# A change to a kernel

A Trainium2 kernel in raw Bass. Each change is traced through the code before it is run; then its result is given, and at the end why.

## The inputs

From the reference program:

~~~python
kernel_name = 'mk_seq_postln_d1_jaxref_r8_47a452'
~~~

The reference program's inputs, by name, type and shape:

~~~text
L0_attn_x: float32 [2, 512, 256]
L0_attn_Wq: float32 [256, 256]
L0_attn_Wk: float32 [256, 256]
L0_attn_Wv: float32 [256, 256]
L0_attn_Wg1: float32 [256, 16]
L0_attn_Wg2: float32 [16, 256]
L0_attn_bg2: float32 [256]
L0_attn_Wgate: float32 [256, 256]
L0_attn_norm_w: float32 [16]
L0_attn_Wo: float32 [256, 256]
L0_ffn_gate_w: float32 [64, 256]
L0_ffn_gate_up_proj: float32 [64, 256, 192]
L0_ffn_down_proj: float32 [64, 96, 256]
L0_ffn_shared_gate_w: float32 [192, 256]
L0_ffn_shared_up_w: float32 [192, 256]
L0_ffn_shared_down_w: float32 [256, 192]
~~~

## The kernel

This version passes the check below. Parts that the changes do not touch are left out, as marked.

~~~python
from contextlib import ExitStack
import numpy as np
import concourse.bass as bass
import concourse.mybir as mybir
F32 = mybir.dt.float32
U32 = mybir.dt.uint32
I32 = mybir.dt.int32
ALU = mybir.AluOpType
ACT = mybir.ActivationFunctionType
AX = mybir.AxisListType
P = 128
B, L, HID = 2, 512, 256
T = B * L
NT = T // P
TPB = L // P
KC = HID // P
H, D = 16, 16
C = 64
LOWR = 16
GLN = 16.0
EPS = 1e-5
E, K, CAP = 64, 6, 64
I = 96
SI = 192
SM = SI // I
NP = E // 2
ROW = HID + 3 * K
WCOL, ICOL, DCOL = HID, HID + K, HID + 2 * K
NOWHERE = 8192
RING = 12
GXR = 6
HEAD, TAIL = 4, 6
RING_FIRST, RING_END = HEAD - 2, NP - TAIL + 1
FIRST = RING_FIRST + RING
EXTRA = NP - RING_END
C_ID, C_BLK, C_TRI, C_ONE, C_CAUS, C_SCAN, C_EI, C_D, C_ECOL, C_PAR, C_EPS, C_END = np.cumsum(
# ... lines 37 to 53 left out
def alive(m, n):
    return not isinstance(m, int) or 0 <= m < n
def weight_place(p):
    return p if p < FIRST else RING_FIRST + (p - RING_FIRST) % RING if p < RING_END else p - RING_END + FIRST
def first(m):
    return isinstance(m, int) and m == 0
def build(nc, consts, x, Wq, Wk, Wv, Wg1, Wg2, bg2, Wgate, norm_w, Wo, gate_w, gup, down, sg_w, su_w, sd_w, out):
    slots = nc.dram_tensor("slot_rows", [E * CAP, ROW], F32, kind="Internal").ap()
    parts = nc.dram_tensor("choice_rows", [T * K, HID], F32, kind="Internal").ap()
    x_rows = x.rearrange("b (t p) h -> (b t) p h", p=P)
    out_rows = out.rearrange("b (t p) h -> (b t) p h", p=P)
    with ExitStack() as ctx:
        def sb(name, shape, dt=F32):
            return ctx.enter_context(nc.sbuf_tensor(name, shape, dt))
        def ps(name, shape):
            return ctx.enter_context(nc.psum_tensor(name, shape, F32))
        def sem(name):
            return ctx.enter_context(nc.semaphore(name))
        def views(region, *shapes):
            at, out = 0, []
            for shape in shapes:
                n, axes = int(np.prod(shape)), "abc"[:len(shape)]
                v = region[:, at:at + n]
                if len(shape) > 1:
                    v = v.rearrange(f"p ({' '.join(axes)}) -> p {' '.join(axes)}", **dict(zip(axes, shape)))
                out.append(v)
                at += n
            return out
        cst = sb("cst", [P, C_END])
        ident, blk, tri, ones = (cst[:, a:a + P] for a in (C_ID, C_BLK, C_TRI, C_ONE))
        caus = cst[:, C_CAUS:C_CAUS + C].bitcast(I32)
        scan_keep = cst[:, C_SCAN:C_SCAN + KC * P]
# ... lines 86 to 116 left out
        EQ = sb("EQ", [P, KC * P])
        EK = sb("EK", [P, KC * P])
# ... lines 119 to 131 left out
        on = sb("on", [P, HID])
# ... lines 133 to 165 left out
        gxT = Sst[:, 0:2, :]
        sg = Sst[:, 2, 0:2 * I].rearrange("p (a n) -> p a n", a=2)
        hid = Sst[:, 3, 0:2 * I].rearrange("p (a n) -> p a n", a=2)
        hidT = Sst[0:I, 4, :].rearrange("p (a t) -> p a t", a=2)
        junk = sb("junk", [P, K])
        wsel = sb("wsel", [P, GXR])
        dsel = sb("dsel", [P, GXR])
        dest = [sb(f"dest{b}", [P, 1], U32) for b in range(GXR)]
        eo = [soft[:, b // 2, b % 2 * HID:(b % 2 + 1) * HID] for b in range(GXR)]
        sh_g = [sb(f"sh_g{b}", [I, SM, P]) for b in range(2)]
        sh_h = [sb(f"sh_h{b}", [I, SM, P]) for b in range(2)]
        base = x1_all
        cin = [wgu_r[:, 2 * m:2 * m + 2, :, :].rearrange("p a b n -> p (a b n)") for m in range(NT)]
        half_sum = [x1T_all[:, b * K // 2:(b + 1) * K // 2, :].rearrange("p a n -> p (a n)") for b in range(2)]
        bnf = sb("bnf", [P, 6])
        mvf = sb("mvf", [P, 2])
        vf_ln = sb("vf_ln", [P, 1])
        rstdf = sb("rstdf", [P, 1])
        res = [Sst[:, m, :] for m in range(NT)]
        tA, tB, QK, VO, PX, X7 = (ps(n, [P, 512]) for n in ("tA", "tB", "QK", "VO", "PX", "X7"))
        SC = ps("SC", [P, 4, 4 * C])
        SCb = SC[:, :, :].rearrange("p (b u) n -> p b (u n)", b=2)
        OG = VO
        XTb, GUb, DNb = (tA, tB), (QK, VO), (PX, X7)
        HTb = (SC[:, 0, :], SC[:, 2, :])
        SHb = (QK, tB)
        SDb = CSb = (SC[:, 0, :], SC[:, 2, :])
        s = {}
        for n in ("ident cst w_low w_val w_gate w_qk w_out raw nw xall fill zero pre prefilled wo_ready low1 "
                  "rawT rawE xTp xT lowp low Vp V zp qk absd expd lnd gk Dc ex ab kh qh kbd khTp Kt sc am fc Pp T0 T1 U "
                  "og sq sigm qbd ms msl rs sgt on of oTp oT Wop y mv vs vl rst x1 x1Tp x1T x1c x1Tc lgp lg mx ix nmx es idx oh "
                  "sel wr cum acc pm pos sf slot xrow rec "
                  "xtp xt gu sig hid hTp hT dn ev wd dsel dest "
                  "sgp sil shh sdp base hsum csp bnf mvf vfl rsf res").split():
            s[n] = sem("s_" + n)
        d_xin = [sem(f"d_xin{b}") for b in range(2)]
        d_scat = [sem(f"d_scat{b}") for b in range(2)]
        d_w = [sem(f"d_w{k}") for k in range(FIRST + EXTRA)]
        d_gx = [sem(f"d_gx{k}") for k in range(GXR)]
        d_put = [sem(f"d_put{k}") for k in range(GXR)]
        d_cin = [sem(f"d_cin{m}") for m in range(NT)]
        d_out = sem("d_out")
        EARLY = range(0, 5)
        LATE = range(5, NT)
        NRAW = 4 * 16
        def half(m, par, per):
            return (m + (1 if par else 2)) * (per // 2)
        def run_tiles(eng, body):
            for i in range(-2, 2):
                body(i, i % 2)
            with eng.Fori(1, NT // 2 - 1) as h:
                body(h * 2, 0)
                body(h * 2 + 1, 1)
            for i in range(NT - 2, NT + 2):
                body(i, i % 2)
        def run_pairs(eng, body):
            for k in range(HEAD):
                body(k, k, 0)
            with eng.Fori(0, (NP + 2 - HEAD - TAIL) // RING) as h:
                for k in range(HEAD, HEAD + RING):
                    body(h * RING + k, k, h)
            for p in range(NP + 2 - TAIL, NP + 2):
                body(p, p, 0)
        def run_shared(eng, body, tiles):
            for m in range(tiles.start, tiles.stop + 1):
                body(m, m < tiles.stop, m > tiles.start)
        def slot_loads(k, h):
            return h * (16 * RING // GXR) + (k // GXR + 1) * 16
        def put_done(k, h):
            return h * (16 * RING // GXR) + (k // GXR + 2) * 16
        def weight_loads(k, h):
            return h * 32 + ((k - RING_FIRST) // RING + 1) * 32 if RING_FIRST <= k < RING_END else 32
        block = ctx.enter_context(nc.Block())
        @block.sync
        def _(sp):
            def load_x(m, par):
                sp.dma_start(x_in[par][:, :], x_rows[m]).then_inc(d_xin[par], 16)
            def load_weight(t, w, n):
                sp.dma_start(t[:, :, :], w.rearrange("(c p) n -> p c n", p=P)).then_inc(s[n], 16)
            sp.dma_start(ident, consts[:, C_ID:C_ID + P]).then_inc(s["ident"], 16)
            load_x(0, 0)
            load_weight(wg1, Wg1, "w_low")
# ... lines 248 to 264 left out
                sp.dma_start(nw_col[h * D:(h + 1) * D, :], norm_w.rearrange("(d a) -> d a", a=1)).then_inc(s["nw"], 16)
            sp.wait_ge(s["xTp"], 2)
            load_x(3, 1)
            sp.wait_ge(s["fill"], 2)
            sp.dma_start(slots.rearrange("(p a) n -> p a n", p=P),
                          filler[:, 0:1, :].to_broadcast([P, E * CAP // P, ROW])).then_inc(s["prefilled"], 16)
            def load_weights(q):
                at = weight_place(q)
                sp.dma_start(wgu_r[:, at, :, :], gup[2 * q:2 * q + 2].rearrange("e (c p) n -> p (e c) n", p=P))\
                    .then_inc(d_w[at], 16)
                sp.dma_start(wdn_r[0:I, at, :, :], down[2 * q:2 * q + 2].rearrange("e p n -> p e n")).then_inc(d_w[at], 16)
            def load_slots(p):
                sp.dma_start(gx[:, p % GXR, :], slots[p * P:(p + 1) * P]).then_inc(d_gx[p % GXR], 16)
            for m in range(4, NT + 3):
                if m < NT:
                    sp.wait_ge(s["xTp"], m - 1)
                    load_x(m, m % 2)
                else:
                    sp.wait_ge(s["y"], m - 5)
                for q in range(2 * m - 8, 2 * m - 6):
                    load_weights(q)
            sp.wait_ge(s["og"], NT)
            for q in range(RING_END, NP):
                load_weights(q)
            for par in range(2):
                sp.wait_ge(d_scat[par], half(NT - 2 + par, par, K * 16))
            for p in range(GXR):
                load_slots(p)
            q = FIRST
            for p in range(GXR, NP):
                sp.wait_ge(s["xtp"], p - GXR + 1)
                sp.wait_ge(s["dsel"], p - GXR + 1)
                load_slots(p)
                if q < RING_END and p >= FIRST - 3 + (q - FIRST) * 3 // 2:
                    sp.wait_ge(s["dn"], q - RING + 1)
                    load_weights(q)
                    q += 1
            for k in range(GXR):
                sp.wait_ge(d_put[k], 16 * (1 + len(range(k, NP, GXR))))
            for m in range(NT):
                sp.dma_start(cin[m], parts[m * P * K:(m + 1) * P * K].rearrange("(p k) h -> p (k h)", k=K))\
                    .then_inc(d_cin[m], 16)
            for m in range(NT):
                sp.wait_ge(s["res"], m + 1)
                sp.dma_start(out_rows[m], res[m]).then_inc(d_out, 16)
            sp.wait_ge(d_out, 16 * NT)
        @block.gpsimd
        def _(pool):
            pool.memset(low[:, :], 1.0).then_inc(s["low1"], 1)
            pool.memset(filler[:, :, :], 0.0).then_inc(s["fill"], 1)
            pool.wait_ge(s["fill"], 1)
            pool.memset(filler[:, :, ICOL:ICOL + K], -1.0).then_inc(s["fill"], 1)
            pool.memset(zeros[:, :], 0.0).then_inc(s["zero"], 1)
            for b in range(2):
                pool.memset(Vbd[b][:, :, :], 0.0).then_inc(s["pre"], 1)
                pool.memset(Vz[b][:, :, :], 0.0).then_inc(s["pre"], 1)
            pool.memset(Qbd[:, :, :, :], 0.0).then_inc(s["pre"], 1)
            pool.memset(Am[:, :, :, :], 0.0).then_inc(s["pre"], 1)
            pool.memset(fb[1][:, :], 1.0).then_inc(s["pre"], 1)
            pool.memset(sel_acc[:, :], 0.0).then_inc(s["pre"], 1)
            for b in range(B):
                pool.memset(Sst[:, b * (TPB + 1), :], 0.0).then_inc(s["pre"], 1)
            def fill_choice_rows():
                pool.wait_ge(s["zero"], 1)
                pool.wait_ge(s["prefilled"], 16)
                for k in range(GXR):
                    a, b = k * T // P // GXR, (k + 1) * T // P // GXR
                    pool.dma_start(parts.rearrange("(p a) n -> p a n", p=P)[:, a * K:b * K, :].rearrange("p (a b) n -> p a (b n)", b=3),
                                   zeros[:, :].unsqueeze(1).to_broadcast([P, (b - a) * K // 3, 3 * HID])).then_inc(d_put[k], 16)
            def coefficients(m, par):
                pool.wait_ge(s["ab"], m + 1)
                if alive(m - 2, NT):
                    pool.wait_ge(s["T1"], m - 1)
                pool.nop(nofuse=True)
                for c in range(2):
                    a = fa[par][:, :].rearrange("p (g c) -> p c g", c=2)[:, c, :]
                    b = (fb[par] if c else fb[1 - par])[:, :].rearrange("p (g c) -> p c g", c=2)[:, 1 - c, :]
                    pool.tensor_tensor(fc[par][:, c, :], a, b, ALU.mult).then_inc(s["fc"], 1)
            def dispatch(m, par):
                pool.wait_ge(s["xrow"], m + 1)
                pool.wait_ge(s["wr"], m + 1)
                pool.wait_ge(s["slot"], m + 1)
                pool.nop(nofuse=True)
                for k in range(K):
                    pool.indirect_dma_start(slots, bass.IndirectOffsetOnAxis(ap=slot_u[par][:, k:k + 1], axis=0),
                                            rows[par][:, :], None, bounds_check=last_slot,
                                            oob_is_err=False).then_inc(d_scat[par], 16)
            def tile_step(i, par):
                if alive(i + 1, NT):
                    coefficients(i + 1, 1 - par)
                if first(i):
                    fill_choice_rows()
                if alive(i - 2, NT):
                    dispatch(i - 2, par)
# ... lines 359 to 362 left out
            def put(p, k, h):
                if k >= 2:
                    q = (k - 2) % GXR
                    pool.wait_ge(s["dest"], p - 1)
                    pool.wait_ge(s["ev"], p - 1)
                    pool.nop(nofuse=True)
                    pool.indirect_dma_start(parts, bass.IndirectOffsetOnAxis(ap=dest[q][:, :], axis=0),
                                            eo[q][:, :], None, bounds_check=last_part, oob_is_err=False)\
                        .then_inc(d_put[q], 16)
            run_pairs(pool, put)
        @block.tensor
        def _(pe):
            def mm(o, a, b, start, stop=True):
                return pe.matmul(o, a, b, start=start, stop=stop, skip_group_check=True)
            def t_weights():
                pe.wait_ge(s["raw"], NRAW)
                for c in range(KC):
                    pe.transpose(SCb[:, 0, c * E:(c + 1) * E], raw_g[:, c * P:(c + 1) * P], ident[0:E, 0:E])
                for n, bank in enumerate((SCb[:, 1, :], PX)):
                    for c in range(KC):
                        for m in range(SM):
                            pe.transpose(bank[:, c * SI + m * I:c * SI + (m + 1) * I],
                                         raw_s[n][:, m, c * P:(c + 1) * P], ident[0:I, 0:I])
                for m in range(SM):
                    for c in range(KC):
                        last = pe.transpose(X7[0:I, m * HID + c * P:m * HID + (c + 1) * P],
                                            raw_d[:, c, m * I:(m + 1) * I], ident)
                last.then_inc(s["rawT"], 1)
            def t_x(m, par):
                if first(m):
                    pe.wait_ge(s["ident"], 16)
                pe.wait_ge(d_xin[par], half(m, par, 16))
                if alive(m - 3, NT):
                    pe.wait_ge(s["y"], m - 2)
                for c in range(KC):
                    last = pe.transpose(tA[:, c * P:(c + 1) * P], x_in[par][:, c * P:(c + 1) * P], ident)
                last.then_inc(s["xTp"], 1)
            def t_k(m, par):
                pe.wait_ge(s["kh"], m + 1)
                pe.wait_ge(s["qh"], m + 1)
                for c in range(KC):
                    last = pe.transpose(QK[:, c * P:(c + 1) * P], Kh[:, c, :], ident)
                last.then_inc(s["khTp"], 1)
            def scores(m, par):
                pe.wait_ge(s["kbd"], m + 1)
                pe.wait_ge(s["qbd"], m + 1)
                if first(m):
                    pe.wait_ge(s["rawE"], 4)
                if alive(m - 1, NT):
                    pe.wait_ge(s["am"], m)
                for u in range(KC * 2):
                    last = mm(SC[:, u, :], Kbd[:, u, :, :].rearrange("p a s -> p (a s)"),
                              Qbd[:, u, :, :].rearrange("p j s -> p (j s)"), True)
                last.then_inc(s["sc"], 1)
            def t_o(m, par):
                pe.wait_ge(s["of"], m + 1)
                if alive(m + 2, NT):
                    pe.wait_ge(s["xT"], m + 3)
                for c in range(KC):
                    last = pe.transpose(tA[:, 256 + c * P:256 + (c + 1) * P], of[:, c * P:(c + 1) * P], ident)
                last.then_inc(s["oTp"], 1)
            def low_rank(m, par):
                pe.wait_ge(s["xT"], m + 1)
                if first(m):
                    pe.wait_ge(s["w_low"], 16)
                if alive(m - 1, NT):
                    pe.wait_ge(s["kh"], m)
                    pe.wait_ge(s["qh"], m)
                for c in range(KC):
                    last = mm(QK[0:LOWR, HID:HID + P], wg1[:, c, :], xT[:, c, :], c == 0, c == KC - 1)
                last.then_inc(s["lowp"], 1)
            def values(m, par):
                if first(m):
                    pe.wait_ge(s["w_val"], 16)
                if alive(m - 2, NT):
                    pe.wait_ge(s["on"], m - 1)
                for a in range(2):
                    for c in range(KC):
                        last = mm(VO[:, a * HID:(a + 1) * HID], xTd[:, 2 * c + a, :, :].rearrange("p h t -> p (h t)"),
                                  wv[:, c, :], c == 0, c == KC - 1)
                last.then_inc(s["Vp"], 1)
            def output_gate(m, par):
                if alive(m - 1, NT):
                    pe.wait_ge(s["sgt"], m)
                if first(m):
                    pe.wait_ge(s["w_gate"], 3 * 16)
                for c in range(KC):
                    mm(tB[:, HID:2 * HID], xT[:, c, :], wg[:, c, :], c == 0, c == KC - 1)
            def decay_in(m, par):
                pe.wait_ge(s["low"], m + 1)
                for g in range(KC):
                    last = mm(tB[:, g * P:(g + 1) * P], wg2[:, g * P:(g + 1) * P], low[:, :], False)
                last.then_inc(s["zp"], 1)
            def queries_keys(m, par):
                if first(m):
                    pe.wait_ge(s["w_qk"], 2 * 16)
                else:
                    pe.wait_ge(s["Kt"], m)
                for w, o in ((wq, 0), (wk, HID)):
                    for g in range(KC):
                        for c in range(KC):
                            last = mm(QK[:, o + g * P:o + (g + 1) * P], w[:, c, g * P:(g + 1) * P],
                                      xT[:, c, :], c == 0, c == KC - 1)
                last.then_inc(s["qk"], 1)
            def out_proj(m, par):
                pe.wait_ge(s["oT"], m + 1)
                if first(m):
                    pe.wait_ge(s["wo_ready"], 2)
                for c in range(KC):
                    last = mm(tA[:, 0:HID], oT[:, c, :], wo[:, c, :], c == 0, c == KC - 1)
                last.then_inc(s["Wop"], 1)
            def state(m, par):
                pe.wait_ge(s["Kt"], m + 1)
                pe.wait_ge(s["V"], m + 1)
                if alive(m - 1, NT):
                    pe.wait_ge(s["U"], 2 * m)
                if alive(m - 3, NT):
                    pe.wait_ge(s["pm"], m - 2)
                for g in range(KC):
                    last = mm(PX[:, g * HID:(g + 1) * HID].rearrange("p (c n) -> p c n", c=2), Kt[:, g * P:(g + 1) * P],
                              Vz[par][:, :, g * P:(g + 1) * P], True)
                last.then_inc(s["Pp"], 1)
            def t_x1(m, par):
                pe.wait_ge(s["x1"], m + 1)
                for c in range(KC):
                    last = pe.transpose(X7[:, c * P:(c + 1) * P], x1s[par][:, c * P:(c + 1) * P], ident)
                last.then_inc(s["x1Tp"], 1)
            def count(m, par):
                pe.wait_ge(s["sel"], m + 1)
                if alive(m - 1, NT):
                    pe.wait_ge(s["acc"], m)
                    pe.wait_ge(s["pm"], m)
                if alive(m + 2, NT):
                    pe.wait_ge(s["U"], 2 * m + 6)
                mm(PX[:, 0:E], tri, sel[:, :], True, False)
                mm(PX[:, 0:E], ones, sel_acc[:, :], False).then_inc(s["cum"], 1)
            def attend(m, par):
                if alive(m + 1, NT):
                    pe.wait_ge(s["V"], m + 2)
                pe.wait_ge(s["am"], m + 1)
                for c in range(2):
                    for u in range(P // D):
                        g, j = u // 4, u % 4
                        mm(OG[c * C:(c + 1) * C, u * 32:(u + 1) * 32], Am[:, 2 * g + c, j, :],
                           Vbd[par][:, 8 * c + u, :], u == 0, False)
            def attend_state(m, par):
                for c in range(2):
                    pe.wait_ge(s[f"T{c}"], m + 1)
                    for g in range(KC):
                        last = mm(OG[c * C:(c + 1) * C, g * P:(g + 1) * P], Qh[par][:, g, c * C:(c + 1) * C],
                                  Tst[c][:, g, :], False)
                last.then_inc(s["og"], 1)
            def logits(m, par):
                pe.wait_ge(s["x1T"], m + 1)
                if alive(m - 1, NT):
                    pe.wait_ge(s["lg"], m)
                for c in range(KC):
                    last = mm(X7[:, HID:HID + E], x1T[:, c, :], gwT[:, c, :], c == 0, c == KC - 1)
                last.then_inc(s["lgp"], 1)
            def shared_in(m, halves):
                par = m % 2
                if 0 in halves:
# ... lines 525 to 529 left out
                    elif m == LATE.start:
                        pe.wait_ge(s["hT"], NP)
                        pe.wait_ge(s["xt"], NP)
                    if m >= 2:
                        pe.wait_ge(s["shh"], m - 1)
                for a in halves:
                    for n in range(2):
                        for c in range(KC):
                            last = mm(SHb[par][0:I, (2 * a + n) * P:(2 * a + n + 1) * P], sT[n][:, c, a * I:(a + 1) * I],
                                      x1T_all[:, m, c * P:(c + 1) * P], c == 0, c == KC - 1)
                if SM - 1 in halves:
                    last.then_inc(s["sgp"], 1)
            def shared_step(m, gate_up, down_prev):
# ... lines 543 to 545 left out
                if down_prev:
# ... lines 547 to 549 left out
                    if m >= 3:
                        pe.wait_ge(s["base"], m - 2)
                    for a in range(SM):
                        last = mm(SDb[1 - par], sh_h[1 - par][:, a, :], sdT[:, a, :], a == 0, a == SM - 1)
                    last.then_inc(s["sdp"], 1)
            def tile_step(i, par):
# ... lines 556 to 600 left out
            for m in range(EARLY.start + 1, EARLY.stop + 1):
                shared_step(m, 1 < m < EARLY.stop, True)
            def pair_step(p, k, h):
                if alive(p, NP):
                    pe.wait_ge(d_gx[k % GXR], slot_loads(k, h))
                    if alive(p - 2, NP):
                        pe.wait_ge(s["xt"], p - 1)
                    elif p == 1:
                        pe.wait_ge(s["shh"], EARLY.stop)
                    for c in range(KC):
                        last = pe.transpose(XTb[k % 2][:, c * P:(c + 1) * P], gx[:, k % GXR, c * P:(c + 1) * P], ident)
                    last.then_inc(s["xtp"], 1)
                if alive(p - 2, NP):
                    if k == 2:
                        pe.wait_ge(s["base"], EARLY.stop)
                    pe.wait_ge(s["hid"], p - 1)
                    pe.transpose(HTb[k % 2][0:I, 0:P], hid[:, k % 2, :], ident).then_inc(s["hTp"], 1)
                if alive(p - 1, NP):
                    q, r = (k - 1) % 2, weight_place(k - 1)
                    pe.wait_ge(d_w[r], weight_loads(k - 1, h))
                    pe.wait_ge(s["xt"], p)
                    if alive(p - 3, NP):
                        pe.wait_ge(s["hid"], p - 2)
                    for c in range(KC):
                        for e in range(2):
                            last = mm(GUb[q][e * CAP:(e + 1) * CAP, 0:2 * I], gxT[:, q, c * P + e * CAP:c * P + (e + 1) * CAP],
                                      wgu_r[:, r, 2 * e + c, :], c == 0, c == KC - 1)
                    last.then_inc(s["gu"], 1)
                if alive(p - 2, NP):
                    q, r = k % 2, weight_place(k - 2)
                    pe.wait_ge(s["hT"], p - 1)
                    if alive(p - 4, NP):
                        pe.wait_ge(s["ev"], p - 3)
                    for e in range(2):
                        last = mm(DNb[q][e * CAP:(e + 1) * CAP, 0:HID], hidT[:, q, e * CAP:(e + 1) * CAP],
                                  wdn_r[0:I, r, e, :], True)
                    last.then_inc(s["dn"], 1)
            run_pairs(pe, pair_step)
            run_shared(pe, shared_step, LATE)
            for m in range(NT):
                pe.wait_ge(s["hsum"], m + 1)
                if m >= 2:
                    pe.wait_ge(s["res"], m - 1)
                else:
                    pe.wait_ge(s["base"], NT)
                for k in range(K // 2):
                    mm(CSb[m % 2], ident, half_sum[m % 2][:, k * HID:(k + 1) * HID], k == 0, False)
                mm(CSb[m % 2], ident, base[:, m, :], False).then_inc(s["csp"], 1)
        @block.scalar
        def _(act):
            act.preload_act_table_set("natural_log_exp_and_others")
            def copy(o, i):
                return act.activation(o, i, ACT.Copy)
            def gate_in(m, par):
                act.wait_ge(s["og"], m + 1)
                act.activation(sq[:, :], OG[:, 0:HID], ACT.Square).then_inc(s["sq"], 1)
            def rms(m, par):
                act.wait_ge(s["ms"], m + 1)
                act.activation(ms_ln[:, :], ms[:, :], ACT.Ln, bias=eps_col, scale=1.0 / D).then_inc(s["msl"], 1)
                act.wait_ge(s["msl"], m + 1)
                act.activation(rs[:, :], ms_ln[:, :], ACT.Exp, scale=-0.5).then_inc(s["rs"], 1)
            def ev_x(m, par):
                act.wait_ge(s["xTp"], m + 1)
                copy(xT[:, :, :].rearrange("p c t -> p (c t)"), tA[:, 0:256])
                copy(xTd[:, :, :, :], tA[:, 0:256].rearrange("p (u t) -> p u t", t=C).unsqueeze(2)
                     .to_broadcast([P, KC * 2, 2, C])).then_inc(s["xT"], 1)
            def ev_k(m, par):
                act.wait_ge(s["khTp"], m + 1)
                copy(Kt[:, :], QK[:, 0:HID]).then_inc(s["Kt"], 1)
            def ev_o(m, par):
                act.wait_ge(s["oTp"], m + 1)
                copy(oT[:, :, :].rearrange("p c t -> p (c t)"), tA[:, 256:512]).then_inc(s["oT"], 1)
            def ev_low(m, par):
                act.wait_ge(s["lowp"], m + 1)
                if first(m):
                    act.wait_ge(s["low1"], 1)
                copy(low[0:LOWR, :], QK[0:LOWR, HID:HID + P]).then_inc(s["low"], 1)
            def ev_v(m, par):
                act.wait_ge(s["Vp"], m + 1)
                v = VO[:, :].rearrange("p (u n) -> p u n", n=2 * D)
                for h in range(2):
                    copy(Vbd[par][h * C:(h + 1) * C, :, h * D:(h + 1) * D], v[h * C:(h + 1) * C, :, h * D:(h + 1) * D])
                for c in range(2):
                    last = copy(Vz[par][c * C:(c + 1) * C, c, :], VO[c * C:(c + 1) * C, c * HID:(c + 1) * HID])
                last.then_inc(s["V"], 1)
            def soft(m, par):
                act.wait_ge(s["zp"], m + 1)
                act.activation(z_abs[:, :], tB[:, :], ACT.Abs).then_inc(s["absd"], 1)
                act.wait_ge(s["absd"], m + 1)
                act.activation(z_exp[:, :], z_abs[:, :], ACT.Exp, scale=-1.0).then_inc(s["expd"], 1)
                act.wait_ge(s["expd"], m + 1)
                if alive(m - 1, NT):
                    act.wait_ge(s["gk"], m)
                if first(m):
                    act.wait_ge(s["cst"], 16)
                act.activation(z_ln[:, :], z_exp[:, :], ACT.Ln, bias=ones[:, 0:1]).then_inc(s["lnd"], 1)
            def ln_std(m, par):
                act.wait_ge(s["mv"], m + 1)
                act.activation(dev2[:, :], y[:, :], ACT.Square, bias=nmean[:, :], accum_out=vsum[:, :]).then_inc(s["vs"], 1)
                act.wait_ge(s["vs"], m + 1)
                act.activation(v_ln[:, :], vsum[:, :], ACT.Ln, bias=eps_col, scale=1.0 / HID).then_inc(s["vl"], 1)
                act.wait_ge(s["vl"], m + 1)
                act.activation(rstd[:, :], v_ln[:, :], ACT.Exp, scale=-0.5).then_inc(s["rst"], 1)
# ... lines 704 to 716 left out
            def ev_x1(m, par):
                act.wait_ge(s["x1Tp"], m + 1)
                if alive(m - 1, NT):
                    act.wait_ge(s["x1Tc"], m)
                copy(x1T[:, :, :].rearrange("p c t -> p (c t)"), X7[:, 0:256]).then_inc(s["x1T"], 1)
            def keep_x1(m, par):
                act.wait_ge(s["x1"], m + 1)
                act.nop(nofuse=True)
                copy(x1_all[:, bass.ds(m, 1), :].rearrange("p a h -> p (a h)"), x1s[par][:, :]).then_inc(s["x1c"], 1)
            def keep_x1T(m, par):
                act.wait_ge(s["x1T"], m + 1)
                act.nop(nofuse=True)
                copy(x1T_all[:, bass.ds(m, 1), :].rearrange("p a h -> p (a h)"),
                     x1T[:, :, :].rearrange("p c t -> p (c t)")).then_inc(s["x1Tc"], 1)
            def fill_rows(m, par):
                act.wait_ge(s["x1c"], m + 1)
                if alive(m - 2, NT):
                    act.wait_ge(d_scat[par], half(m - 2, par, K * 16))
                act.nop(nofuse=True)
                copy(rows[par][:, 0:HID], x1_all[:, bass.ds(m, 1), :].rearrange("p a h -> p (a h)")).then_inc(s["xrow"], 1)
            def ev_logits(m, par):
                act.wait_ge(s["lgp"], m + 1)
                copy(lg[:, :], X7[:, HID:HID + E]).then_inc(s["lg"], 1)
            def spread_q(m, par):
                act.wait_ge(s["qh"], m + 1)
                for j in range(4):
                    r = slice(32 * j, 32 * j + 32)
                    last = copy(Qbd[r, :, j, :], Qh[par][r, :, :].rearrange("p g (c t) -> p (g c) t", c=2))
                last.then_inc(s["qbd"], 1)
            def softmax(m, par):
                act.wait_ge(s["nmx"], m + 1)
                act.activation(e64[:, :], lg[:, :], ACT.Exp, bias=nmx[:, :], accum_out=esum[:, :])
                act.activation(e8[:, :], mx8[:, :], ACT.Exp, bias=nmx[:, :]).then_inc(s["es"], 1)
# ... lines 750 to 802 left out
            def shared_step(m, gate_up, down_prev):
                if gate_up:
                    par = m % 2
                    act.wait_ge(s["sgp"], m + 1)
                    if m >= 2:
                        act.wait_ge(s["shh"], m - 1)
                    g = SHb[par][0:I, :].rearrange("p (a n t) -> p a n t", a=SM, n=2)
                    act.activation(sh_g[par][:, :, :], g[:, :, 0, :], ACT.Silu).then_inc(s["sil"], 1)
            run_shared(act, shared_step, EARLY)
            def pair_step(p, k, h):
                if alive(p, NP):
                    act.wait_ge(s["xtp"], p + 1)
                    if alive(p - 2, NP):
                        act.wait_ge(s["gu"], p - 1)
                    copy(gxT[:, k % 2, :], XTb[k % 2][:, 0:HID]).then_inc(s["xt"], 1)
                if alive(p - 1, NP):
                    q = (k - 1) % 2
                    act.wait_ge(s["gu"], p)
                    if alive(p - 3, NP):
                        act.wait_ge(s["hid"], p - 2)
                    act.activation(sg[:, q, :], GUb[q][:, 0:I], ACT.Silu).then_inc(s["sig"], 1)
                if alive(p - 2, NP):
                    q, r = k % 2, (k - 2) % GXR
                    act.wait_ge(s["dn"], p - 1)
                    act.wait_ge(s["wd"], p - 1)
                    act.wait_ge(d_put[r], put_done(k - 2 - GXR, h))
                    act.activation(eo[r][:, :], DNb[q][:, 0:HID], ACT.Copy, scale=wsel[:, r:r + 1]).then_inc(s["ev"], 1)
# ... lines 830 to 832 left out
            def final_std(m):
                act.wait_ge(s["mvf"], m + 1)
                act.activation(vf_ln[:, :], mvf[:, 1:2], ACT.Ln, bias=eps_col).then_inc(s["vfl"], 1)
                act.wait_ge(s["vfl"], m + 1)
                act.activation(rstdf[:, :], vf_ln[:, :], ACT.Exp, scale=-0.5).then_inc(s["rsf"], 1)
# ... lines 838 to 840 left out
        def _(dve):
            dve.wait_ge(s["cst"], 16)
            dve.wait_ge(s["pre"], 10)
            def keep_weights():
                dve.wait_ge(s["rawT"], 1)
                dve.tensor_copy(gwT[:, :, :].rearrange("p c e -> p (c e)"), SCb[:, 0, 0:KC * E]).then_inc(s["rawE"], 1)
                for n, bank in enumerate((SCb[:, 1, :], PX)):
                    dve.tensor_copy(sT[n][:, :, :].rearrange("p c i -> p (c i)"), bank[:, 0:KC * SI]).then_inc(s["rawE"], 1)
                dve.tensor_copy(sdT[:, :, :].rearrange("p m h -> p (m h)"), X7[0:I, :]).then_inc(s["rawE"], 1)
            def scale_wo():
                dve.wait_ge(s["w_out"], 16)
                dve.wait_ge(s["nw"], 16 * (P // D))
                for c in range(KC):
                    dve.tensor_scalar(wo[:, c, :], wo[:, c, :], nw_col[:, 0:1], None, ALU.mult).then_inc(s["wo_ready"], 1)
            def squares(m, par):
                dve.wait_ge(s["sq"], m + 1)
                dve.tensor_reduce(ms[:, :], sq[:, :].rearrange("p (h d) -> p h d", d=D), AX.X, ALU.add).then_inc(s["ms"], 1)
            def gated(m, par):
                dve.wait_ge(s["rs"], m + 1)
                dve.tensor_tensor(on[:, :].rearrange("p (h d) -> p h d", d=D),
                                  OG[:, 0:HID].rearrange("p (h d) -> p h d", d=D),
                                  rs[:, :].unsqueeze(2).to_broadcast([P, H, D]), ALU.mult).then_inc(s["on"], 1)
                dve.wait_ge(s["on"], m + 1)
                dve.tensor_tensor(of[:, :], on[:, :], sgate[par][:, :], ALU.mult).then_inc(s["of"], 1)
            def causal(m, par):
                dve.wait_ge(s["sc"], m + 1)
                dve.nop(nofuse=True)
                dve.copy_predicated(Am[:, :, :, :], caus.unsqueeze(1).unsqueeze(1).to_broadcast([P, 4, 4, C]),
                                    SC[:, :, :].rearrange("p u (j t) -> p u j t", t=C)).then_inc(s["am"], 1)
            def post_sum(m, par):
                if first(m):
                    dve.wait_ge(s["xall"], 16)
                dve.wait_ge(s["Wop"], m + 1)
                dve.scalar_tensor_tensor(y[:, :], tA[:, 0:HID], 1.0, x_all[:, bass.ds(m, 1), :].rearrange("p a h -> p (a h)"),
                                         ALU.mult, ALU.add, accum_out=ysum[:, :]).then_inc(s["y"], 1)
            def post_mean(m, par):
                dve.wait_ge(s["y"], m + 1)
                dve.tensor_scalar(nmean[:, :], ysum[:, :], -1.0 / HID, None, ALU.mult).then_inc(s["mv"], 1)
            def post_norm(m, par):
                dve.wait_ge(s["rst"], m + 1)
                if alive(m - 2, NT):
                    dve.wait_ge(s["x1c"], m - 1)
                dve.tensor_scalar(x1s[par][:, :], y[:, :], nmean[:, :], rstd[:, :], ALU.add, ALU.mult)\
                    .then_inc(s["x1"], 1)
            def queried_state(m, par, c):
# ... lines 886 to 894 left out
                for g in range(KC):
                    last = dve.scalar_tensor_tensor(Tst[c][:, g, :], src[:, g, :], fc[par][:, c, g:g + 1], blk,
                                                    ALU.mult, ALU.mult)
                last.then_inc(s[f"T{c}"], 1)
            def closing_state(m, par, c):
                slot = m + m // TPB + 1
                dst = Sst[:, bass.ds(slot, 1), :].rearrange("p a (g n) -> p (a g) n", g=KC) if c else Umid[:, :, :]
                dve.wait_ge(s[f"T{c}"], m + 1)
                dve.wait_ge(s["Pp"], m + 1)
                dve.tensor_tensor(dst, PX[:, :].rearrange("p (g c n) -> p g c n", g=KC, c=2)[:, :, c, :],
                                  Tst[c][:, :, :], ALU.add).then_inc(s["U"], 1)
            def log_sigmoid(m, par):
                dve.wait_ge(s["lnd"], m + 1)
                dve.scalar_tensor_tensor(lsg[:, :], tB[:, :], 0.0, z_ln[:, :], ALU.min, ALU.subtract).then_inc(s["gk"], 1)
            def decay(m, par):
                dve.wait_ge(s["gk"], m + 1)
                dve.tensor_tensor_scan(Dc[:, :, :].rearrange("p u s -> p (u s)"), lsg[:, 0:HID], scan_keep, 0.0,
                                       ALU.add, ALU.mult).then_inc(s["Dc"], 1)
            def silu_gate(m, par):
                dve.wait_ge(s["sigm"], m + 1)
                dve.tensor_tensor(sgate[par][:, :], tB[:, HID:2 * HID], sigm[:, :], ALU.mult).then_inc(s["sgt"], 1)
            def decayed(m, par):
                dve.wait_ge(s["qk"], m + 1)
                dve.wait_ge(s["ex"], m + 1)
                dve.tensor_tensor(Kh[:, :, :].rearrange("p g t -> p (g t)"), QK[:, HID:2 * HID], EK[:, :], ALU.mult)\
                    .then_inc(s["kh"], 1)
                dve.scalar_tensor_tensor(Qh[par][:, :, :].rearrange("p g t -> p (g t)"), QK[:, 0:HID], D ** -0.5,
                                         EQ[:, :], ALU.mult, ALU.mult).then_inc(s["qh"], 1)
                dve.wait_ge(s["kh"], m + 1)
                for h in range(2):
                    last = dve.tensor_scalar(Kbd[:, :, h, :], Kh[:, :, :].rearrange("p g (c t) -> p (g c) t", c=2),
                                             cst[:, C_PAR + h:C_PAR + h + 1], None, ALU.mult)
                last.then_inc(s["kbd"], 1)
            def top8(m, par):
                dve.wait_ge(s["lg"], m + 1)
                dve.nop(nofuse=True)
                dve.max(mx8[:, :], lg[:, :]).then_inc(s["mx"], 1)
            def top8_index(m, par):
                dve.wait_ge(s["mx"], m + 1)
                dve.tensor_scalar(nmx[:, :], mx8[:, 0:1], -1.0, None, ALU.mult).then_inc(s["nmx"], 1)
                dve.max_index(ix8[:, :], mx8[:, :], lg[:, :]).then_inc(s["ix"], 1)
            def index_as_float(m, par):
                dve.wait_ge(s["ix"], m + 1)
                dve.tensor_copy(idx_f[:, :], ix8[:, 0:K]).then_inc(s["idx"], 1)
            def one_hot(m, par):
                dve.wait_ge(s["idx"], m + 1)
                dve.tensor_tensor(oh[:, :, :], eiota.unsqueeze(1).to_broadcast([P, K, E]),
                                  idx_f[:, :].unsqueeze(2).to_broadcast([P, K, E]), ALU.is_equal).then_inc(s["oh"], 1)
            def selection(m, par):
                dve.wait_ge(s["oh"], m + 1)
                dve.tensor_reduce(sel[:, :], oh[:, :, :].rearrange("p k e -> p e k"), AX.X, ALU.add).then_inc(s["sel"], 1)
            def place(m, par):
# ... lines 947 to 949 left out
                dve.tensor_tensor(pm[:, :, :], PX[:, 0:E].unsqueeze(1).to_broadcast([P, K, E]), oh[:, :, :],
                                  ALU.mult).then_inc(s["pm"], 1)
                dve.tensor_tensor(sel_acc[:, :], sel_acc[:, :], sel[:, :], ALU.add).then_inc(s["acc"], 1)
                dve.wait_ge(s["rec"], m + 1)
                if alive(m - 2, NT):
                    dve.wait_ge(d_scat[par], half(m - 2, par, K * 16))
                dve.tensor_scalar(rows[par][:, WCOL:WCOL + K], e8[:, 0:K], erec[:, :], None, ALU.mult)
                dve.tensor_copy(rows[par][:, ICOL:ICOL + K], idx_f[:, :])
                dve.tensor_copy(rows[par][:, DCOL:DCOL + K], cst[:, bass.ds(C_D + m * K, K)]).then_inc(s["wr"], 1)
                dve.wait_ge(s["pm"], m + 1)
                dve.tensor_reduce(pos[:, :], pm[:, :, :], AX.X, ALU.add).then_inc(s["pos"], 1)
            def place_end(m, par):
                dve.wait_ge(s["pos"], m + 1)
                dve.tensor_scalar(over[:, :], pos[:, :], CAP - 0.5, float(NOWHERE), ALU.is_ge, ALU.mult)
                dve.scalar_tensor_tensor(slot_f[:, :], idx_f[:, :], float(CAP), pos[:, :], ALU.mult, ALU.add).then_inc(s["sf"], 1)
                dve.wait_ge(s["sf"], m + 1)
                dve.tensor_tensor(slot_u[par][:, :], slot_f[:, :], over[:, :], ALU.add).then_inc(s["slot"], 1)
            def shared_hidden(m):
                par = m % 2
                dve.wait_ge(s["sil"], m + 1)
                if m >= 2:
                    dve.wait_ge(s["sdp"], m - 1)
                u = SHb[par][0:I, :].rearrange("p (a n t) -> p a n t", a=SM, n=2)
                dve.tensor_tensor(sh_h[par][:, :, :], sh_g[par][:, :, :], u[:, :, 1, :], ALU.mult).then_inc(s["shh"], 1)
            def shared_step(m, gate_up, down_prev):
                if gate_up and m >= 2:
                    shared_hidden(m)
                if down_prev:
                    dve.wait_ge(s["sdp"], m)
                    dve.wait_ge(s["xrow"], m)
                    dve.tensor_tensor(base[:, m - 1, :], x1_all[:, m - 1, :], SDb[(m - 1) % 2], ALU.add).then_inc(s["base"], 1)
            def tile_step(i, par):
                now, nxt, prev = alive(i, NT), alive(i + 1, NT), alive(i - 1, NT)
# ... lines 983 to 1003 left out
                    one_hot(i - 2, par)
                if last:
                    post_mean(i - 1, 1 - par)
                if nxt:
                    decay(i + 1, 1 - par)
                if late:
                    selection(i - 2, par)
                if done:
                    shared_hidden(0)
                    shared_hidden(1)
                if prev and not last:
                    post_sum(i - 1, 1 - par)
                    post_mean(i - 1, 1 - par)
                if start:
                    keep_weights()
                if nxt:
                    silu_gate(i + 1, 1 - par)
                    decayed(i + 1, 1 - par)
                if last:
                    squares(i, par)
                if prev and not after:
                    post_norm(i - 1, 1 - par)
                if late:
                    place(i - 2, par)
                if now and not last:
                    squares(i, par)
                if after:
                    post_norm(i - 1, 1 - par)
                if late:
                    place_end(i - 2, par)
                if now:
                    gated(i, par)
                if nxt:
                    causal(i + 1, 1 - par)
                if start:
                    scale_wo()
            run_tiles(dve, tile_step)
            run_shared(dve, shared_step, EARLY)
            def pair_step(p, k, h):
                if alive(p, NP):
                    r = k % GXR
                    dve.wait_ge(d_gx[r], slot_loads(k, h))
                    dve.wait_ge(d_put[r], put_done(k - GXR, h))
                    ecol = cst[:, bass.ds(C_ECOL + p, 1)]
                    dve.scalar_tensor_tensor(junk[:, :], gx[:, r, ICOL:ICOL + K], ecol, gx[:, r, WCOL:WCOL + K],
                                             ALU.is_equal, ALU.mult, accum_out=wsel[:, r:r + 1]).then_inc(s["wd"], 1)
                    dve.wait_ge(s["wd"], p + 1)
                    dve.scalar_tensor_tensor(junk[:, :], gx[:, r, ICOL:ICOL + K], ecol, gx[:, r, DCOL:DCOL + K],
                                             ALU.is_equal, ALU.mult, accum_out=dsel[:, r:r + 1]).then_inc(s["dsel"], 1)
                    dve.wait_ge(s["dsel"], p + 1)
                    dve.tensor_scalar(dest[r][:, :], dsel[:, r:r + 1], float(NOWHERE), None, ALU.add).then_inc(s["dest"], 1)
                if alive(p - 2, NP):
                    dve.wait_ge(s["hTp"], p - 1)
                    if alive(p - 4, NP):
                        dve.wait_ge(s["dn"], p - 3)
                    dve.tensor_copy(hidT[:, k % 2, :], HTb[k % 2][0:I, 0:P]).then_inc(s["hT"], 1)
                if alive(p - 1, NP):
                    q = (k - 1) % 2
                    dve.wait_ge(s["sig"], p)
                    dve.tensor_tensor(hid[:, q, :], sg[:, q, :], GUb[q][:, I:2 * I], ALU.mult).then_inc(s["hid"], 1)
            run_pairs(dve, pair_step)
            run_shared(dve, shared_step, LATE)
            def halves(m):
                dve.wait_ge(d_cin[m], 16)
                if m >= 2:
                    dve.wait_ge(s["csp"], m - 1)
                dve.tensor_tensor(half_sum[m % 2][:, :], cin[m][:, 0:K // 2 * HID], cin[m][:, K // 2 * HID:K * HID], ALU.add)\
                    .then_inc(s["hsum"], 1)
            def stats(m):
                dve.wait_ge(s["csp"], m + 1)
                dve.bn_stats(bnf[:, :], CSb[m % 2]).then_inc(s["bnf"], 1)
                dve.wait_ge(s["bnf"], m + 1)
                dve.bn_aggr(mvf[:, :], bnf[:, :]).then_inc(s["mvf"], 1)
            def norm(m):
                dve.wait_ge(s["rsf"], m + 1)
                dve.tensor_scalar(res[m], CSb[m % 2], mvf[:, 0:1], rstdf[:, :], ALU.subtract, ALU.mult)\
                    .then_inc(s["res"], 1)
            halves(0)
            halves(1)
            for m in range(NT):
                stats(m)
                if m + 2 < NT:
                    halves(m + 2)
                norm(m)
_INS = ["L0_attn_x", "L0_attn_Wq", "L0_attn_Wk", "L0_attn_Wv", "L0_attn_Wg1", "L0_attn_Wg2", "L0_attn_bg2",
        "L0_attn_Wgate", "L0_attn_norm_w", "L0_attn_Wo", "L0_ffn_gate_w", "L0_ffn_gate_up_proj", "L0_ffn_down_proj",
        "L0_ffn_shared_gate_w", "L0_ffn_shared_up_w", "L0_ffn_shared_down_w"]
def kernel(**inputs):
    import concourse.bacc as bacc
    from concourse.bass_utils import run_bass_kernel_spmd
    nc = bacc.Bacc("TRN2", target_bir_lowering=False, num_devices=1)
    arrays = {"consts": constants()}
    args = [nc.dram_tensor("consts", arrays["consts"].shape, F32, kind="ExternalInput").ap()]
    for name in _INS:
        a = np.ascontiguousarray(inputs[name])
        arrays[f"in_{name}"] = a
        args.append(nc.dram_tensor(f"in_{name}", a.shape, mybir.dt.from_np(a.dtype), kind="ExternalInput").ap())
    args.append(nc.dram_tensor("result", (B, L, HID), F32, kind="ExternalOutput").ap())
    build(nc, *args)
    r = run_bass_kernel_spmd(nc, [arrays], core_ids=[0])
    return r.results[0]["result"]
~~~

## The check

Each version is built for the chip and then run in the instruction-level simulator with its race detector on. The run must end, and the outputs must be finite and agree with the reference within bounds. A version can fail by a data race, a semaphore race, a deadlock, NaN or inf, wrong values, a read of memory that it has not written, or a refusal by the build. The simulator fills memory that was never written with NaN and refuses most reads of bytes that still belong to an earlier tile.

## Change 1, to the kernel above

~~~diff
--- before.py
+++ after.py
@@ -301,9 +301,13 @@
                     q += 1
             for k in range(GXR):
                 sp.wait_ge(d_put[k], 16 * (1 + len(range(k, NP, GXR))))
-            for m in range(NT):
+            for m in range(NT - 1):
                 sp.dma_start(cin[m], parts[m * P * K:(m + 1) * P * K].rearrange("(p k) h -> p (k h)", k=K))\
                     .then_inc(d_cin[m], 16)
+            for a in range(2):
+                at = slice(a * (K // 2) * HID, (a + 1) * (K // 2) * HID)
+                sp.dma_start(cin[NT - 1][:, at], parts[(NT - 1) * P * K:].rearrange("(p k) h -> p (k h)", k=K)[:, at])\
+                    .then_inc(d_cin[NT - 1], 16)
             for m in range(NT):
                 sp.wait_ge(s["res"], m + 1)
                 sp.dma_start(out_rows[m], res[m]).then_inc(d_out, 16)
@@ -638,14 +642,23 @@
             run_pairs(pe, pair_step)
             run_shared(pe, shared_step, LATE)
             for m in range(NT):
-                pe.wait_ge(s["hsum"], m + 1)
+                if m < NT - 1:
+                    pe.wait_ge(s["hsum"], m + 1)
+                else:
+                    pe.wait_ge(d_cin[m], 16)
                 if m >= 2:
                     pe.wait_ge(s["res"], m - 1)
                 else:
                     pe.wait_ge(s["base"], NT)
+                mm(CSb[m % 2], ident, base[:, m, :], True, False)
+                rows_in = half_sum[m % 2] if m < NT - 1 else cin[m]
                 for k in range(K // 2):
-                    mm(CSb[m % 2], ident, half_sum[m % 2][:, k * HID:(k + 1) * HID], k == 0, False)
-                mm(CSb[m % 2], ident, base[:, m, :], False).then_inc(s["csp"], 1)
+                    last = mm(CSb[m % 2], ident, rows_in[:, k * HID:(k + 1) * HID], False)
+                if m == NT - 1:
+                    pe.wait_ge(d_cin[m], 32)
+                    for k in range(K // 2, K):
+                        last = mm(CSb[m % 2], ident, rows_in[:, k * HID:(k + 1) * HID], False)
+                last.then_inc(s["csp"], 1)
         @block.scalar
         def _(act):
             act.preload_act_table_set("natural_log_exp_and_others")
@@ -1040,6 +1053,15 @@
             run_tiles(dve, tile_step)
             run_shared(dve, shared_step, EARLY)
             def pair_step(p, k, h):
+                if alive(p - 2, NP):
+                    dve.wait_ge(s["hTp"], p - 1)
+                    if alive(p - 4, NP):
+                        dve.wait_ge(s["dn"], p - 3)
+                    dve.tensor_copy(hidT[:, k % 2, :], HTb[k % 2][0:I, 0:P]).then_inc(s["hT"], 1)
+                if alive(p - 1, NP):
+                    q = (k - 1) % 2
+                    dve.wait_ge(s["sig"], p)
+                    dve.tensor_tensor(hid[:, q, :], sg[:, q, :], GUb[q][:, I:2 * I], ALU.mult).then_inc(s["hid"], 1)
                 if alive(p, NP):
                     r = k % GXR
                     dve.wait_ge(d_gx[r], slot_loads(k, h))
@@ -1052,15 +1074,6 @@
                                              ALU.is_equal, ALU.mult, accum_out=dsel[:, r:r + 1]).then_inc(s["dsel"], 1)
                     dve.wait_ge(s["dsel"], p + 1)
                     dve.tensor_scalar(dest[r][:, :], dsel[:, r:r + 1], float(NOWHERE), None, ALU.add).then_inc(s["dest"], 1)
-                if alive(p - 2, NP):
-                    dve.wait_ge(s["hTp"], p - 1)
-                    if alive(p - 4, NP):
-                        dve.wait_ge(s["dn"], p - 3)
-                    dve.tensor_copy(hidT[:, k % 2, :], HTb[k % 2][0:I, 0:P]).then_inc(s["hT"], 1)
-                if alive(p - 1, NP):
-                    q = (k - 1) % 2
-                    dve.wait_ge(s["sig"], p)
-                    dve.tensor_tensor(hid[:, q, :], sg[:, q, :], GUb[q][:, I:2 * I], ALU.mult).then_inc(s["hid"], 1)
             run_pairs(dve, pair_step)
             run_shared(dve, shared_step, LATE)
             def halves(m):
@@ -1082,7 +1095,7 @@
             halves(1)
             for m in range(NT):
                 stats(m)
-                if m + 2 < NT:
+                if m + 2 < NT - 1:
                     halves(m + 2)
                 norm(m)
 _INS = ["L0_attn_x", "L0_attn_Wq", "L0_attn_Wk", "L0_attn_Wv", "L0_attn_Wg1", "L0_attn_Wg2", "L0_attn_bg2",
~~~

### Trace

1. The hunks in order.
   - SP: the whole-tile load loop over `cin[m]` now covers m = 0..6. `cin[7]` is filled by two DMAs of column halves 0:768 and 768:1536, both incrementing `d_cin[7]` by 16.
   - PE final loop: tile 7 waits on `d_cin[7]` at 16 and later at 32 instead of on `hsum`. `base` is now the first matmul of each group, with start=True. Tile 7 reads `cin[7]` directly in six matmuls, in banks `CSb[m % 2]`.
   - DVE `pair_step`: the `hidT` copy and the `hid` product move ahead of the `wsel`/`dsel`/`dest` block, with their waits on `hTp`, `dn` and `sig`.
   - DVE final loop: `m + 2 < NT - 1` removes `halves(7)`.

2. Shapes of the split load. `cin[7]` is `wgu_r[:, 14:16, :, :]` flattened. Each slot holds 4 by 192 = 768 floats, so `cin[7]` has 1536 = K*HID columns. `at` is 0:768 and then 768:1536. The source `parts[7*128*6:]` has 6144 - 5376 = 768 rows, and `(p k) h -> p (k h)` gives [128, 1536]. Both halves match in shape, and together they cover the tile. Both sides have 128 partitions outermost, so each DMA spreads over 16 engines. No address is out of range.

3. Are the old contents of slots 14 and 15 still being read when the DMAs start? `weight_place` puts pairs 27 and 28 there (FIRST = 14, RING_END = 27). SP first waits for every `d_put[k]` at its total. The puts wait on `ev`, which follows `dn`, and PE issues each pair's `dn` after that pair's `gu` matmuls. All 32 rows are therefore put, each after its own pair's weight reads. The lines `sp.wait_ge(d_put[k], ...)` still stand before both loads.

4. DVE `pair_step` reordered: can a cycle arise?
   - Trip p = 0: only the `wd`/`dsel`/`dest` block runs.
   - Trip p = 1: DVE waits `sig` 1 first. ACT step 1 needs `xtp` 2 and `gu` 1. PE step 1 needs `d_gx[1]`, then `xt` 1 and `d_w`. None of these needs DVE's step-1 `dest` block.
   - Trip p = 2: DVE waits `hTp` 1. PE step 2 waits `hid` 1, given in DVE step 1. Then `sig` 2 needs `gu` 2, which comes after the `hTp` in PE step 2. ACT reaches `sig` before its `ev` wait in the same step.
   - Middle trip p = 16: ACT's `ev` waits `wd` 15, given in DVE step 14. Pool waits `dest` 15, also step 14. SP's load of pair 16 waits `dsel` 11, given in step 10. `dn` 13 is given in PE step 15.
   - Last trips p = 32, 33: the `wd`/`dsel`/`dest` block is not alive. `hTp` 31 and 32 need `hid` 31 and 32, the second given in DVE step 32.
   No wait points forward to the moved block, so there is no cycle here.

5. Buffers in that reorder. `hid[:, q]` for pair p-1 overwrites pair p-3, whose transpose is covered by `hTp` ≥ p-1, waited earlier in the same step. At p = 3 `hTp` is waited at 2. `hidT[:, k % 2]` overwrites pair p-4's data, with `dn` ≥ p-3 kept beside it. The `junk`, `wsel`, `dsel` and `dest` block keeps its own waits (`d_gx`, `d_put`, `wd`, `dsel`), and none of those buffers is touched by the moved instructions. The waits moved with their instructions; none was lost.

6. PE group order. The banks are `SC[:, 0, :]` and `SC[:, 2, :]`; SC rows are 256 floats, so these lie in two separate 2 KiB banks. Tile 0: `base` with start=True clears the bits and writes, then three matmuls accumulate, and the last increments `csp`. Tile 6 does the same. Tile 7 adds six `cin` slices of 256 columns after `base`. The old sum was (first half + second half) over three slices plus `base`; the new one has the same seven terms. `base` is read after `s["base"]` reaches NT, waited at m = 0. The previous reader of the bank is `norm(m-2)`, covered by `res` ≥ m-1. The operands are fp32 in SBUF with the identity as stationary, as in the earlier matmuls.

7. Counts on DVE. `halves` runs for 0, 1 and then 2..6 (m = 0..4), so `hsum` reaches 7. PE asks for at most 7, at m = 6. `stats(7)` waits `csp` 8, and eight increments occur. `halves(6)` waits `csp` 5, which `stats(4)` has already waited for. DVE's former wait on `d_cin[7]` went with its only read of that tile.

8. Does `pe.wait_ge(d_cin[m], 16)` at m = 7 prove that columns 0:768 have landed? SP issues both halves back to back with no wait between:
   - `cin[NT - 1][:, at]` with a = 0, `.then_inc(d_cin[NT - 1], 16)`;
   - the same with a = 1, on the same semaphore.
   The DMA page of the Trainium skill says that each of the up to 16 engines posts its own +1 as it finishes, and that two DMAs in flight on one semaphore can reach a threshold of 16 by a mixture of their increments. For example, twelve engines finish the first half and four of them also finish the second: the count is 16 while four engines' partitions of the first half are still outstanding. The PE would then read stale columns of `cin[7]`, the old expert weights.

9. Could another wait close this? PE at m = 7 also waits `s["res"]` ≥ 6. `res` 6 comes from `norm(5)`, which depends on `d_cin[0..6]` through `halves`, never on `d_cin[7]`. The page also states that completion on one queue is not FIFO, so arrival of the earlier loads says nothing here either. Being late in time is no ordering. The wait at 32 is sound because 32 is the full total, but it stands after the three matmuls over slices 0..2.

10. Do existing doubled increments differ? `d_w[at]` also takes two DMAs per load, but `weight_loads` waits only for multiples of 32, the full total. `w_gate` is waited at 48. The new 16 out of 32 is an intermediate threshold with both DMAs outstanding.

11. Weighing. The DVE reorder, the matmul order and the dropped `halves(7)` all close. The one fault is the wait at 16 on `d_cin[7]`, which increments of either DMA can meet. It is present on every schedule as a property of the program, although the values may well come out right in a simulated order. The unordered read of `cin[7]` is its consequence, so the report should name the semaphore first. The forecast is a semaphore race at the PE's wait for 16 on `d_cin[7]`.

Verdict before the run: it fails with a semaphore race (chance of passing: 6 in 100).

### Result

The version failed with a semaphore race.

~~~text
SemaphoreRace: PE (I-1664) waits for semaphore $252 d_cin7 >= 16, which can be met by SP (I-271) (incremented it to 16) and also by SP (I-272) (incremented it to 32): on hardware the wait may pass after either.
~~~

## Trying a fix

Step 8 found it: PE's wait for 16 on `d_cin7` can be met by SP's I-271 or I-272. Each half needs its own count; `s["prefilled"]`, idle long before, serves the second half at 32 and keeps both loads in flight without another semaphore.

~~~diff
--- before.py
+++ after.py
@@ -308,5 +308,5 @@
                 at = slice(a * (K // 2) * HID, (a + 1) * (K // 2) * HID)
                 sp.dma_start(cin[NT - 1][:, at], parts[(NT - 1) * P * K:].rearrange("(p k) h -> p (k h)", k=K)[:, at])\
-                    .then_inc(d_cin[NT - 1], 16)
+                    .then_inc(s["prefilled"] if a else d_cin[NT - 1], 16)
             for m in range(NT):
                 sp.wait_ge(s["res"], m + 1)
@@ -656,5 +656,5 @@
                     last = mm(CSb[m % 2], ident, rows_in[:, k * HID:(k + 1) * HID], False)
                 if m == NT - 1:
-                    pe.wait_ge(d_cin[m], 32)
+                    pe.wait_ge(s["prefilled"], 32)
                     for k in range(K // 2, K):
                         last = mm(CSb[m % 2], ident, rows_in[:, k * HID:(k + 1) * HID], False)
~~~

`d_cin[7]` now totals 16 from one DMA, and 32 on `prefilled` is the full total of filler and second half. Pool's earlier wait for 16 precedes its `d_put` fills, whose totals SP awaits before issuing the half, so the new increment is ordered after that wait. The risk is a left-out use of `prefilled`, or a fault in the reordered `pair_step` that the first message hid; both look unlikely. Chance of passing: 90 in 100.

The patched version passed the check.

The pass confirms that the race is gone with both halves still in flight together; it was not run on a chip. This is a cure: PE waits for a full total before each set of slices. That `prefilled` has no other increment rests on left-out lines. "Each half needs its own count" is too strong: an SP wait for the first half before issuing the second would do, giving up their overlap.

## Why change 1 failed

A wait is safe against an increment that it did not count but that can also meet it only if that increment is ordered after the wait, or after the increments that it counted. The second half's increments were ordered after neither. The DMA page of the Trainium skill gives the reason: up to 16 engines finish independently. Before the change, one DMA per `d_cin[m]` made 16 the full total.

A chip would be exposed too: that page reports stale partitions on trn2 with two DMAs in flight on one semaphore. Here PE could read old weights in slot 14, which is columns 0:768 of `cin[7]`; its reads of slot 15 followed the wait for the full total. This kernel was not run on a chip.

The trace in hindsight. The forecast was right. Step 8 decided it by adding up the engine increments, and step 9 ruled out the other waits as an order.

Step 4 is false in "`dn` 13 is given in PE step 15". PE step p handles pair p-2 and brings `dn` to p-1, so `dn` 13 comes in step 14. The conclusion about cycles stands, since that is earlier still. Step 3 miscounts in "All 32 rows": there are 32 puts, one for each pair, of up to 128 rows each. Its order stands for the `d_put` totals that SP waits for.

The pass of the patched version, which keeps the DVE reorder, the `base`-first matmul order and the dropped `halves(7)`, agrees with the conclusions of steps 4 to 7 under the simulator. The declaration of `wgu_r` is left out; its slot size in step 2 follows from the printed loads and `gu` matmuls.

To carry over. When one load is split into two DMAs so that a consumer can start on the first part, check that no wait uses a partial total of a semaphore that both increment while both are in flight. Give each part a full total of its own to wait for, or issue the second part only after the first has landed.
